# A change to a kernel

A Trainium2 kernel in raw Bass. Each change is traced through the code before it is run; then its result is given, and at the end why.

## The reference

~~~python
import numpy as np
import jax
import jax.numpy as jnp
def _softmax(x, axis=-1):
    return jax.nn.softmax(x, axis=axis)
def _gelu(x):
    return jax.nn.gelu(x, approximate=True)
def _silu(x):
    return jax.nn.silu(x)
def _sigmoid(x):
    return jax.nn.sigmoid(x)
def _layernorm(x, axis=-1, eps=1e-05):
    m = jnp.mean(x, axis=axis, keepdims=True)
    v = jnp.var(x, axis=axis, keepdims=True)
    return (x - m) / jnp.sqrt(v + eps)
def _scatter_add(tgt, idx, src, axis=0):
    return tgt.at[idx].add(src)
def _segment_sum(src, seg, n):
    return jax.ops.segment_sum(src, seg, n)
kernel_name = 'mk_sandwich_d1_jaxref_r8_87afa9'
def setup_inputs(seed: int=0):
    np.random.seed(seed)
    _w = jnp.asarray
    def _L0_attn_setup():
        import jax, jax.numpy as jnp
        import numpy as np
        from jax import lax
        D_MODEL = 128
        N_HEADS = 8
        D_HEAD = 64
        D_INNER = N_HEADS * D_HEAD
        B, T = (4, 512)
        LN_EPS = 1e-05
        NORM_EPS = 1e-12
        key = jax.random.key(seed)
        ks = jax.random.split(key, 6)
        s_proj = (2.0 / (D_MODEL + D_INNER)) ** 0.5
        x = jax.random.normal(ks[0], (B, T, D_MODEL), jnp.float32)
        Wq = jax.random.normal(ks[1], (D_MODEL, D_INNER), jnp.float32) * s_proj
        Wk = jax.random.normal(ks[2], (D_MODEL, D_INNER), jnp.float32) * s_proj
        Wv = jax.random.normal(ks[3], (D_MODEL, D_INNER), jnp.float32) * s_proj
        Wa = jax.random.normal(ks[4], (D_MODEL, D_INNER), jnp.float32) * s_proj
        ba = jnp.full((D_INNER,), 3.0, jnp.float32)
        Wo = jax.random.normal(ks[5], (D_INNER, D_MODEL), jnp.float32) * s_proj
        gamma = jnp.ones((D_MODEL,), jnp.float32)
        beta = jnp.zeros((D_MODEL,), jnp.float32)
        return {'x': x, 'Wq': Wq, 'Wk': Wk, 'Wv': Wv, 'Wa': Wa, 'ba': ba, 'Wo': Wo, 'gamma': gamma, 'beta': beta}
    _L0_attn_in = _L0_attn_setup()
    def _L0_ffn_setup():
        import jax, jax.numpy as jnp
        import numpy as np
        B, S, D = (1, 256, 128)
        E, K, F = (8, 2, 176)
        NS = 2
        SCALE = 2.5
        def _swiglu_mlp(x, wg, wu, wd):
            return jax.nn.silu(x @ wg) * (x @ wu) @ wd
        key = jax.random.key(seed)
        ks = jax.random.split(key, 8)
        s = 0.02
        return {'hidden_states': jax.random.normal(ks[0], (B, S, D), jnp.float32), 'gate_w': jax.random.normal(ks[1], (E, D), jnp.float32) * s, 'w_gate': jax.random.normal(ks[2], (E, D, F), jnp.float32) * s, 'w_up': jax.random.normal(ks[3], (E, D, F), jnp.float32) * s, 'w_down': jax.random.normal(ks[4], (E, F, D), jnp.float32) * s, 'sw_gate': jax.random.normal(ks[5], (D, F * NS), jnp.float32) * s, 'sw_up': jax.random.normal(ks[6], (D, F * NS), jnp.float32) * s, 'sw_down': jax.random.normal(ks[7], (F * NS, D), jnp.float32) * s}
    _L0_ffn_in = _L0_ffn_setup()
    _d = {'L0_attn_x': _L0_attn_in['x'], 'L0_attn_Wq': _L0_attn_in['Wq'], 'L0_attn_Wk': _L0_attn_in['Wk'], 'L0_attn_Wv': _L0_attn_in['Wv'], 'L0_attn_Wa': _L0_attn_in['Wa'], 'L0_attn_ba': _L0_attn_in['ba'], 'L0_attn_Wo': _L0_attn_in['Wo'], 'L0_attn_gamma': _L0_attn_in['gamma'], 'L0_attn_beta': _L0_attn_in['beta'], 'L0_ffn_gate_w': _L0_ffn_in['gate_w'], 'L0_ffn_w_gate': _L0_ffn_in['w_gate'], 'L0_ffn_w_up': _L0_ffn_in['w_up'], 'L0_ffn_w_down': _L0_ffn_in['w_down'], 'L0_ffn_sw_gate': _L0_ffn_in['sw_gate'], 'L0_ffn_sw_up': _L0_ffn_in['sw_up'], 'L0_ffn_sw_down': _L0_ffn_in['sw_down']}
    _x0 = _d['L0_attn_x']
    _d['L0_attn_x'] = jax.random.normal(jax.random.fold_in(jax.random.key(seed), 1), (8, 1024, 128), dtype=_x0.dtype)
    del _x0
    return _d
def reference(L0_attn_x, L0_attn_Wq, L0_attn_Wk, L0_attn_Wv, L0_attn_Wa, L0_attn_ba, L0_attn_Wo, L0_attn_gamma, L0_attn_beta, L0_ffn_gate_w, L0_ffn_w_gate, L0_ffn_w_up, L0_ffn_w_down, L0_ffn_sw_gate, L0_ffn_sw_up, L0_ffn_sw_down):
    def _L0_attn_ref(x, Wq, Wk, Wv, Wa, ba, Wo, gamma, beta):
        import jax, jax.numpy as jnp
        import numpy as np
        from jax import lax
        D_MODEL = 128
        N_HEADS = 8
        D_HEAD = 64
        D_INNER = N_HEADS * D_HEAD
        B, T = (4, 512)
        LN_EPS = 1e-05
        NORM_EPS = 1e-12
        Bx, Tx, _ = x.shape
        residual = x
        mu = jnp.mean(x, axis=-1, keepdims=True)
        var = jnp.var(x, axis=-1, keepdims=True)
        xn = (x - mu) / jnp.sqrt(var + LN_EPS) * gamma + beta
        def heads(y):
            return jnp.moveaxis(y.reshape(Bx, Tx, N_HEADS, D_HEAD), 1, 0)
        q = heads(xn @ Wq)
        k = heads(xn @ Wk)
        v = heads(xn @ Wv)
        alpha = jax.nn.sigmoid(heads(xn @ Wa + ba))
        knorm = jnp.linalg.norm(k, axis=-1, keepdims=True)
        k = k / jnp.maximum(knorm, NORM_EPS)
        def step(S, inp):
            q_t, k_t, v_t, a_t = inp
            S = a_t[..., None] * S + k_t[..., None] * v_t[..., None, :]
            o_t = jnp.einsum('bhji,bhj->bhi', S, q_t)
            return (S, o_t)
        S0 = jnp.zeros((Bx, N_HEADS, D_HEAD, D_HEAD), x.dtype)
        _, outs = lax.scan(step, S0, (q, k, v, alpha))
        out = jnp.moveaxis(outs, 0, 1).reshape(Bx, Tx, D_INNER) @ Wo
        return out + residual
    def _L0_ffn_ref(hidden_states, gate_w, w_gate, w_up, w_down, sw_gate, sw_up, sw_down):
        import jax, jax.numpy as jnp
        import numpy as np
        B, S, D = (1, 256, 128)
        E, K, F = (8, 2, 176)
        NS = 2
        SCALE = 2.5
        def _swiglu_mlp(x, wg, wu, wd):
            return jax.nn.silu(x @ wg) * (x @ wu) @ wd
        identity = hidden_states
        x = hidden_states.reshape(-1, hidden_states.shape[-1])
        T = x.shape[0]
        logits = x.astype(jnp.float32) @ gate_w.astype(jnp.float32).T
        scores = jax.nn.softmax(logits, axis=-1)
        topk_w, topk_i = jax.lax.top_k(scores, K)
        topk_w = topk_w / (topk_w.sum(-1, keepdims=True) + 1e-20) * SCALE
        combine = jnp.zeros((T, E), jnp.float32).at[jnp.arange(T)[:, None], topk_i].set(topk_w)
        g = jax.nn.silu(jnp.einsum('td,edf->etf', x, w_gate)) * jnp.einsum('td,edf->etf', x, w_up)
        expert_out = jnp.einsum('etf,efd->etd', g, w_down)
        y = jnp.einsum('te,etd->td', combine, expert_out).astype(x.dtype)
        y = y.reshape(identity.shape)
        return y + _swiglu_mlp(identity, sw_gate, sw_up, sw_down)
    x = L0_attn_x
    x = x + _layernorm(_L0_attn_ref(_layernorm(x, axis=-1), L0_attn_Wq, L0_attn_Wk, L0_attn_Wv, L0_attn_Wa, L0_attn_ba, L0_attn_Wo, L0_attn_gamma, L0_attn_beta), axis=-1)
    x = x + _layernorm(_L0_ffn_ref(_layernorm(x, axis=-1), L0_ffn_gate_w, L0_ffn_w_gate, L0_ffn_w_up, L0_ffn_w_down, L0_ffn_sw_gate, L0_ffn_sw_up, L0_ffn_sw_down), axis=-1)
    return x
_drawn_inputs = setup_inputs
def setup_inputs(seed=0):
    import zlib
    import numpy as np
    out = dict(_drawn_inputs(seed))
    spreads = {'L0_attn_ba': (3.0, 0.2), 'L0_attn_gamma': (1.0, 0.2), 'L0_attn_beta': (0.0, 0.1)}
    factors = {}
    for name, (base, spread) in spreads.items():
        noise = np.random.default_rng([zlib.crc32(name.encode()), seed]).standard_normal(out[name].shape)
        drawn = base * np.exp(spread * noise) if base else spread * noise
        out[name] = jnp.asarray(drawn.astype(out[name].dtype))
    for name, factor in factors.items():
        out[name] = (out[name] * factor).astype(out[name].dtype)
    return out
~~~

## The kernel

This version passes the check below. Parts that the changes do not touch are left out, as marked.

~~~python
import concourse.bass as bass
from concourse import mybir
from contextlib import ExitStack
F32 = mybir.dt.float32
F32R = mybir.dt.float32r
U32 = mybir.dt.uint32
ALU = mybir.AluOpType
ACT = mybir.ActivationFunctionType
AX = mybir.AxisListType
B, SEQ, D = 8, 1024, 128
H, DH = 8, 64
P = 128
NT = 4
# ... lines 14 to 28 left out
class AttentionSems:
    def __init__(self, sem):
        self.link = sem("link")
        self.var_ready = sem("var_ready")
        self.rstd_ready = sem("rstd_ready")
        self.wo_done = sem("wo_done")
        self.wo_read = sem("wo_read")
        self.proj_done = sem("proj_done")
        self.act_evac = sem("act_evac")
        self.sq_read = sem("sq_read")
        self.rn_ready = sem("rn_ready")
# ... lines 40 to 45 stand in the diff
        self.xh_ready = sem("xh_ready")
        self.xl_ready = sem("xl_ready")
        self.lv_done = sem("lv_done")
        self.merged = sem("merged")
        self.placed = sem("placed")
        self.q_up = sem("q_up")
        self.q_last = sem("q_last")
        self.k_up = sem("k_up")
        self.carried = sem("carried")
        self.kv_done = sem("kv_done")
        self.s_step = sem("s_step")
        self.within_done = sem("within_done")
        self.o_done = sem("o_done")
        self.ot_ready = sem("ot_ready")
# ... lines 60 to 66 stand in the diff
class MoeSems:
    def __init__(self, sem):
        self.link = sem("link")
        self.var_ready = sem("var_ready")
        self.rstd_ready = sem("rstd_ready")
        self.exp_in = sem("exp_in")
        self.exp_done = sem("exp_done")
        self.wh_ready = sem("wh_ready")
        self.routed = sem("routed")
        self.xhat_ready = sem("xhat_ready")
# ... lines 77 to 87 left out
        self.all = [self.link, self.var_ready, self.rstd_ready, self.exp_in, self.exp_done, self.wh_ready, self.routed,
                    self.xhat_ready, self.xt_done, self.ct_done, self.xtmp, self.xh_ready, self.g_done, self.silu_done,
# ... lines 90 to 92 left out
        self.engine, self.sem, self.n = engine, sem, 0
# ... lines 94 to 97 left out
class Norms:
    def __init__(self, nc, s, st, mv, ve, rs, half):
        self.nc, self.s, self.st, self.mv, self.ve, self.rs, self.half = nc, s, st, mv, ve, rs, half
    def statistics(self, link, lane, src):
        nc, s = self.nc, self.s
        for t in range(NT):
            last = nc.vector.bn_stats(self.st[:, lane, t, :], src(t))
        link(last)
        for t in range(NT):
            last = nc.vector.bn_aggr(self.mv[:, lane, t, :], self.st[:, lane, t, :])
        link(last)
        nc.vector.tensor_scalar(self.ve[:, lane, :], self.mv[:, lane, :, 1], LN_EPS, None, ALU.add).then_inc(s.var_ready, 1)
    def roots(self, pool, counted, lanes):
        pool.wait_ge(self.s.var_ready, counted)
        n, lanes = len(lanes) * NT, slice(lanes[0], lanes[-1] + 1)
        self.nc.gpsimd.tensor_tensor(self.rs[:, lanes, :].rearrange("p l t -> p (l t)"), self.ve[:, lanes, :].rearrange("p l t -> p (l t)"),
                                     self.half[:, 0:n], ALU.pow).then_inc(self.s.rstd_ready, 1)
    def apply(self, v, lane, n, src, dst):
        v.wait_ge(self.s.rstd_ready, n)
        for t in range(NT):
            last = self.nc.vector.tensor_scalar(dst(t), src(t), self.mv[:, lane, t, 0:1], self.rs[:, lane, t:t + 1], ALU.subtract, ALU.mult)
        return last
    def __call__(self, v, link, n, src, dst, lane=0):
        self.statistics(link, lane, src)
        return self.apply(v, lane, n, src, dst)
def build(nc, x, Wq, Wk, Wv, Wa, ba, Wo, gamma, beta, gate_w, w_gate, w_up, w_down, sw_gate, sw_up, sw_down,
# ... lines 124 to 127 left out
    with top:
        def sbuf(ctx, name, shape, dt=F32):
            return ctx.enter_context(nc.sbuf_tensor(name, shape, dt))
        def sem(name):
            return top.enter_context(nc.semaphore(name))
# ... lines 133 to 135 left out
        X = sbuf(top, "X", [P, NG * NT, D])
# ... lines 137 to 143 left out
        XHAT = sbuf(top, "XHAT", [P, NT, D])
        XH2 = sbuf(top, "XH2", [P, NT, D])
        OSUM = sbuf(top, "OSUM", [P, NT, D])
# ... lines 147 to 157 left out
        att = ExitStack()
        with att:
            WH = sbuf(att, "WH", [P, 4, H * DH], F32R)
            WL = sbuf(att, "WL", [P, 4, H * DH], F32R)
            WO = sbuf(att, "WO", [P, NP_, D])
            GW = sbuf(att, "GW", [P, E])
            BA = sbuf(att, "BA", [P, NP_])
# ... lines 165 to 170 stand in the diff
            KSQ = sbuf(att, "KSQ", [P, 2, GT])
            N2 = sbuf(att, "N2", [P, NT, H])
            RN = sbuf(att, "RN", [P, NT, H])
            AL = sbuf(att, "AL", [P, NP_, GT])
            TT = sbuf(att, "TT", [P, NP_, GT])
            V = sbuf(att, "V", [P, NT, H * DH])
            AT = sbuf(att, "AT", [P, 2, NT * 2, P])
            OT = sbuf(att, "OT", [P, NP_, GT])
            KTOK = sbuf(att, "KTOK", [P, 2, NT, P])
            S = sbuf(att, "S", [P, NP_, NT + 1, P])
            XT2 = sbuf(att, "XT2", [P, GT])
            RAW = Q[:, :, 0, :]
            L = [att.enter_context(nc.psum_tensor(f"L{i}", [P, 2 * NT * P], F32)) for i in range(2)]
            PJ = [att.enter_context(nc.psum_tensor(f"PJ{i}", [P, GT], F32)) for i in range(2)]
            OB = [att.enter_context(nc.psum_tensor(f"OB{i}", [P, GT], F32)) for i in range(2)]
            def take_input(act, s, got, slot):
                nc.scalar.activation(XTMP[:, :], got, ACT.Identity, scale=GB[:, 0:1], bias=GB[:, 1:2]).then_inc(s.xn_tmp, 1)
                act.wait_ge(s.xn_tmp, 1)
                nc.scalar.activation(XH[:, slot, :], XTMP[:, :], ACT.Copy).then_inc(s.xh_ready, 1)
            def input_remainder(pool, s, slot):
                pool.wait_ge(s.xh_ready, 1)
                nc.gpsimd.tensor_tensor(XL[:, slot, :], XTMP[:, :], XH[:, slot, :].bitcast(F32), ALU.subtract).then_inc(s.xl_ready, 1)
            def group_tile(g, t):
                if isinstance(g, int):
                    return X[:, g * NT + t, :]
                return X[:, bass.ds(g * NT + t, 1), :].rearrange("p o d -> p (o d)")
# ... lines 197 to 199 left out
            with nc.Block() as block:
# ... lines 201 to 217 left out
                def _(pool):
                    nc.gpsimd.memset(HALF[:, :], -0.5).then_inc(s.q_one, 1)
                    nc.gpsimd.memset(Q0[:, :, :, :], 0.0)
                    pool.wait_ge(s.q_one, 1)
                    norm = norms(s)
                    norm.roots(pool, 1, [0])
                    norm.roots(pool, 2, [0])
                    pool.wait_ge(s.act_evac, 1)
                    nc.gpsimd.tensor_tensor(WL[:, :, :], RAW, WH[:, :, :].bitcast(F32), ALU.subtract).then_inc(s.q_up, 1)
                    input_remainder(pool, s, 0)
                @block.scalar
                def _(act):
                    act.wait_ge(load_w, 4 * 16)
                    nc.scalar.activation(WH[:, :, :], RAW, ACT.Copy).then_inc(s.act_evac, 1)
# ... lines 232 to 234 left out
                def _(pe):
                    pe.wait_ge(load_c, 7 * 16)
                    pe.wait_ge(s.xhat_ready, 1)
                    for t in range(NT):
                        last = nc.tensor.transpose(OB[1][:, t * P:(t + 1) * P], XHAT[:, t, :], ident[:, :])
                    last.then_inc(s.xt_done, 1)
                @block.vector
                def _(v):
                    link, norm = Link(v, s.link), norms(s)
                    v.wait_ge(load_first, 16)
# ... lines 245 to 253 stand in the diff
            def attention_block(g, hf, start=False, first=False, final=False):
                s, other = A[hf], A[1 - hf]
                left_out = lambda it: first and it[0] in "xl" or final and (it in NEXT or it[0] == "t") or start and it not in NEXT
                items = [it for it in sum(FIRST, []) + BETWEEN + sum(SECOND, []) + END if not left_out(it)]
                at_item = {it: i for i, it in enumerate(items)}
                taken = [sum(1 for w, _ in items[:i + 1] if (w == "v") == (items[i][0] == "v")) for i in range(len(items))]
                taken_sem = lambda i: s.v_scaled if items[i][0] == "v" else s.act_evac
                evac = lambda *item: taken[at_item[item]]
# ... lines 262 to 266 left out
                with nc.Block() as block:
# ... lines 268 to 271 left out
                    def _(pe):
                        def item(kind, n):
                            if (kind, n) not in at_item:
                                return
                            i = at_item[kind, n]
                            bank = PJ[i % 2]
                            if i >= 2:
                                pe.wait_ge(taken_sem(i - 2), taken[i - 2])
                            x = 1 - hf if kind == "n" or kind in "kqa" and n >= NP_ else hf
                            if x != hf and not start:
                                pe.wait_ge(s.xl_ready, 1)
                            if kind in "kqa":
                                w, p = "qkva".index(kind), n % NP_
                                cols = slice(p * P, (p + 1) * P)
                                last = split3(bank[:, :], WH[:, w, cols], WL[:, w, cols], XH[:, x, :], XL[:, x, :])
                            elif kind in "nv":
                                w, toks = "qkva".index("k" if kind == "n" else "v"), slice(n * P, (n + 1) * P)
                                last = split3(bank[:, :], XH[:, x, toks], XL[:, x, toks], WH[:, w, :], WL[:, w, :])
                            elif kind in "xt":
                                ready, src = (s.xh2_ready, XH2) if kind == "x" else (s.xhat_ready, XHAT)
                                pe.wait_ge(ready, 1)
                                for t in range(NT):
                                    last = nc.tensor.transpose(bank[:, t * P:(t + 1) * P], src[:, t, :], ident[:, :])
                            elif kind == "l":
                                pe.wait_ge(s.act_evac, evac("x", 0))
                                for t in range(NT):
                                    last = nc.tensor.matmul(bank[:, t * E:(t + 1) * E], XT2[:, t * P:(t + 1) * P], GW[:, :],
                                                            start=True, stop=True)
                            else:
                                pe.wait_ge(s.k_up, up(n // 2, NL - 1, n % 2))
                                for t in range(NT):
                                    last = nc.tensor.transpose(bank[:, t * P:(t + 1) * P], K[:, n, t * P:(t + 1) * P], ident[:, :])
                            last.then_inc(s.proj_done, 1)
                        def level(c, l, i):
# ... lines 306 to 310 left out
                            elif l == 1:
                                if c:
                                    pe.wait_ge(s.q_one, i + 1)
                                pe.wait_ge(s.merged, mg(c, 0, i))
                            else:
# ... lines 316 to 319 left out
                                elif l >= BLOCKS + 2:
# ... lines 321 to 341 left out
                        def within_tiles(c, i):
# ... lines 343 to 345 left out
                            pe.wait_ge(s.v_scaled, NT)
                            if c:
                                pe.wait_ge(s.ot_ready, i + 1)
                            elif i == 0 and not first:
                                pe.wait_ge(s.wo_read, 1)
                            for t in range(NT):
                                for h in range(2):
                                    last = nc.tensor.matmul(OB[i][h * DH:(h + 1) * DH, t * P:(t + 1) * P],
                                                            V[:, t, (2 * p + h) * DH:(2 * p + h + 1) * DH],
                                                            AT[:, i, 2 * t + h, :], start=(t == 0),
                                                            stop=(hf == 0 and t == 0), skip_group_check=True)
# ... lines 357 to 364 left out
                        def from_states(c, i):
                            p = 2 * c + i
                            pe.wait_ge(s.q_last, p + 1)
                            for t in range(1 if hf == 0 else 0, NT):
                                if t:
                                    pe.wait_ge(s.s_step, p * NT + t)
                                else:
                                    pe.wait_ge(s.carried, 1)
                                for h in range(2):
                                    last = nc.tensor.matmul(OB[i][h * DH:(h + 1) * DH, t * P:(t + 1) * P],
                                                            S[:, p, t, h * DH:(h + 1) * DH], Q[:, p, h, t * P:(t + 1) * P],
                                                            start=False, stop=True, skip_group_check=True)
                            last.then_inc(s.o_done, 1)
                        if start:
                            for it in items:
                                item(*it)
                            return
                        for l in range(NL):
# ... lines 383 to 402 stand in the diff
                            within_tiles(1, i)
                            item("r", 2 + i)
                        for i in range(2):
                            key_values(1, i)
                        for i in range(2):
                            from_states(1, i)
                    @block.scalar
                    def _(act):
                        def item(kind, n):
                            if kind == "v" or (kind, n) not in at_item:
                                return
                            i = at_item[kind, n]
                            act.wait_ge(s.proj_done, i + 1)
                            bank = PJ[i % 2]
                            if kind == "k":
                                last = nc.scalar.activation(K[:, n % NP_, :], bank[:, :], ACT.Copy)
                            elif kind == "n":
                                if n >= 2:
                                    act.wait_ge(s.sq_read, n - 1)
                                last = nc.scalar.activation(KSQ[:, n % 2, :], bank[:, :], ACT.Square)
                            elif kind == "q":
                                if not start:
                                    act.wait_ge(s.lv_done, lv(n // 2 - 1, 0, n % 2))
                                    if n >= NP_:
                                        act.wait_ge(s.q_one, n - NP_ + 1)
                                for h in range(2):
                                    rows = slice(h * DH, (h + 1) * DH)
                                    last = nc.scalar.activation(Q0[rows, n % 2, h, :], bank[rows, :], ACT.Copy)
                            elif kind == "a":
                                p = n % NP_
                                last = nc.scalar.activation(AL[:, p, :], bank[:, :], ACT.Sigmoid, bias=BA[:, p:p + 1])
                            elif kind == "t":
                                take_input(act, s, bank[:, :], 1 - hf)
                                act.sem_inc(s.act_evac, 1)
                                return
                            elif kind == "x":
                                last = nc.scalar.activation(XT2[:, :], bank[:, :], ACT.Copy)
                            elif kind == "l":
                                last = nc.scalar.activation(group_of(LG, g - 1), bank[:, 0:NT * E].rearrange("p (t e) -> p t e", e=E), ACT.Copy)
                            else:
                                last = nc.scalar.activation(KTOK[:, n % 2, :, :].rearrange("p t k -> p (t k)"), bank[:, :], ACT.Copy)
                            last.then_inc(s.act_evac, 1)
                        def place(c, l):
                            sz = LEVELS[l]
                            for i in range(2):
                                act.wait_ge(s.lv_done, lv(c, l, i))
                                act.wait_ge(s.merged, mg(c, BLOCKS - 1, i))
                                for b in range(0, P, 2 * sz):
                                    at = BANK[l] * GT
                                    last = nc.scalar.activation(AT[b:b + sz, i, :, b + sz:b + 2 * sz],
                                                                L[i][b:b + sz, at:at + 2 * NT * sz].rearrange("p (n i) -> p n i", i=sz), ACT.Copy)
                                last.then_inc(s.placed, 1)
                        def take_outputs(c, i):
                            act.wait_ge(s.o_done, 2 * c + i + 1)
                            nc.scalar.activation(OT[:, 2 * c + i, :], OB[i][:, :], ACT.Copy).then_inc(s.ot_ready, 1)
                        def last_update(c, i):
                            p = 2 * c + i
                            act.wait_ge(s.lv_done, lv(c, NL - 1, i))
                            for t in range(NT):
                                q = Q[:, p, :, t * P + DH:(t + 1) * P]
                                last = nc.scalar.activation(q, q, ACT.Copy, scale=run_products(p, DH)[:, t, 0:1])
                            last.then_inc(s.q_last, 1)
                        if start:
                            for it in items:
# ... lines 467 to 491 stand in the diff
                    def _(pool):
                        def first_runs(p):
                            pool.wait_ge(s.act_evac, evac("a", p))
                            if p >= NP_ and not start:
                                pool.wait_ge(s.o_done, p - NP_ + 1)
                            nc.gpsimd.tensor_tensor(Q[:, p % NP_, :, :], Q0[:, p % 2, :, :],
                                                    AL[:, p % NP_, :].unsqueeze(1).broadcast_to([P, 2, GT]), ALU.mult).then_inc(s.q_one, 1)
                        def gate_products(c):
# ... lines 500 to 503 left out
                            for n, sz in enumerate((2, 4, 8, 16, 32, 64, 128)):
                                src = AL[:, pair, :] if sz == 2 else TT[:, pair, T_AT[sz // 2]:T_AT[sz // 2] + 2 * GT // sz]
                                src = src.rearrange("p n (m two) -> p n m two", two=2)
                                if n:
                                    pool.wait_ge(s.t_ready, before + n)
                                nc.gpsimd.tensor_tensor(TT[:, pair, T_AT[sz]:T_AT[sz] + GT // sz], src[:, :, :, 0],
                                                        src[:, :, :, 1], ALU.mult).then_inc(s.t_ready, 1)
                        def update(c, l, i):
                            p, sz = 2 * c + i, LEVELS[l]
                            pool.wait_ge(s.lv_done, lv(c, l, i))
                            if c and sz > 1:
                                pool.wait_ge(s.t_ready, l - 1)
                            q = Q[:, p, :, :].rearrange("p h (m two s) -> p h m two s", two=2, s=sz)[:, :, :, 1, :]
                            t = run_products(p, sz)[:, :, 0].unsqueeze(1).unsqueeze(3).broadcast_to([P, 2, GT // sz // 2, sz])
                            nc.gpsimd.tensor_tensor(q, q, t, ALU.mult).then_inc(s.q_up, 1)
                        def key_norms(t):
                            nc.gpsimd.tensor_tensor(RN[:, t, :], N2[:, t, :], HALF[:, 0:H], ALU.pow).then_inc(s.rn_ready, 1)
                        def prepare_next():
                            for p in (NP_, NP_ + 1):
                                first_runs(p)
                            gate_products(2)
                        if start:
# ... lines 526 to 550 stand in the diff
                    def _(v):
                        link, norm = Link(v, s.link), norms(s)
                        def squared_norms():
                            for t in range(NT):
                                v.wait_ge(s.act_evac, evac("n", t))
                                nc.vector.tensor_reduce(N2[:, t, :], KSQ[:, t % 2, :].rearrange("p (h d) -> p h d", d=DH), AX.X, ALU.add).then_inc(s.sq_read, 1)
                            v.wait_ge(s.sq_read, NT)
                            nc.vector.tensor_scalar(N2[:, :, :], N2[:, :, :], NORM_EPS ** 2, None, ALU.max)
                        def scale_values():
                            for t in range(NT):
                                v.wait_ge(s.rn_ready, t + 1)
                                i = at_item["v", t]
                                v.wait_ge(s.proj_done, i + 1)
                                nc.vector.tensor_tensor(V[:, t, :].rearrange("p (h d) -> p h d", d=DH),
                                                        PJ[i % 2][:, :].rearrange("p (h d) -> p h d", d=DH),
# ... lines 566 to 587 stand in the diff
                                    p = 2 * c + i
                                    v.wait_ge(s.lv_done, lv(c, l, i))
                                    if l:
                                        if c and sz > 1:
                                            v.wait_ge(s.t_ready, l - 1)
                                        k = K[:, p, :].rearrange("p (m two s) -> p m two s", two=2, s=sz)[:, :, 0, :]
                                        t = run_products(p, sz)[:, :, 1].unsqueeze(2).broadcast_to([P, GT // sz // 2, sz])
# ... lines 595 to 600 left out
                                    elif l < BLOCKS:
# ... lines 602 to 609 left out
                        def states(c):
                            for i in range(2):
                                p = 2 * c + i
                                v.wait_ge(s.kv_done, p + 1)
                                for t in range(NT):
# ... lines 615 to 617 left out
                                    if t == 0 and hf == 0:
# ... lines 619 to 626 left out
                        if hf:
                            nc.vector.tensor_copy(S[:, :, 0, :], S[:, :, NT, :]).then_inc(s.carried, 1)
                            v.wait_ge(s.carried, 1)
                        if first:
                            v.wait_ge(load_rest, 16)
                        if not final:
                            norm.statistics(link, 1, coming)
# ... lines 634 to 642 stand in the diff
                            squared_norms()
                        states(1)
            def run_products(p, sz):
                src = AL[:, p, :] if sz == 1 else TT[:, p, T_AT[sz]:T_AT[sz] + GT // sz]
                return src.rearrange("p (m two) -> p m two", two=2)
            def output_product(s):
                for t in range(NT):
# ... lines 650 to 653 left out
            def add_residual(v, s, hf):
                v.wait_ge(s.wo_done, 1)
                nc.vector.tensor_tensor(OSUM[:, :, :], OB[0][:, :].rearrange("p (t d) -> p t d", d=D), X1[:, 1 - hf, :, :], ALU.add).then_inc(s.wo_read, 1)
                v.wait_ge(s.wo_read, 1)
            def output_norm(v, link, norm, s, g):
                link(norm(v, link, 1, lambda t: OSUM[:, t, :], lambda t: OSUM[:, t, :]))
                x2 = group_of(X, g - 1)
                link(nc.vector.tensor_tensor(x2, x2, OSUM[:, :, :], ALU.add))
                norm(v, link, 2, lambda t: group_tile(g - 1, t), lambda t: XH2[:, t, :]).then_inc(s.xh2_ready, 1)
            attention_block(-1, 1, start=True)
            attention_block(0, 0, first=True)
# ... lines 665 to 667 left out
            attention_block(NG - 1, 1, final=True)
            with nc.Block() as block:
                s = A[0]
                @block.tensor
                def _(pe):
                    output_product(s)
                    pe.wait_ge(s.xh2_ready, 1)
# ... lines 675 to 686 left out
                def _(pool):
                    norm = norms(s)
                    norm.roots(pool, 1, [0])
                    norm.roots(pool, 2, [0])
                @block.scalar
                def _(act):
                    act.wait_ge(s.xt_done, 1)
                    nc.scalar.activation(XT2[:, :], PJ[0][:, :], ACT.Copy).then_inc(s.xt2_ready, 1)
                    act.wait_ge(s.proj_done, 1)
                    nc.scalar.activation(group_of(LG, NG - 1), PJ[1][:, 0:NT * E].rearrange("p (t e) -> p t e", e=E), ACT.Copy)
        moe = ExitStack()
        with moe:
# ... lines 699 to 702 left out
            WD = sbuf(moe, "WD", [P, NF, D])
# ... lines 704 to 719 left out
            def norm_next(v, link, norm, s, g, n):
                norm(v, link, n, lambda t: tile_of(g, t), lambda t: XHAT[:, t, :]).then_inc(s.xhat_ready, 1)
# ... lines 722 to 725 left out
            def transpose_next(pe, s, g, slot):
                pe.wait_ge(s.xhat_ready, 1)
                for t in range(NT):
                    last = nc.tensor.transpose(C[0][:, t * P:(t + 1) * P], XHAT[:, t, :], ident[:, :])
# ... lines 730 to 738 left out
            def take_next_act(act, s, slot):
                act.wait_ge(s.ct_done, 1)
                nc.scalar.activation(CT[:, slot, :], C[1][0:2 * E, :], ACT.Copy).then_inc(s.xh_ready, 1)
                act.wait_ge(s.xtmp, 1)
                nc.scalar.activation(XH[:, slot, :], XTMP[:, :], ACT.Copy).then_inc(s.xh_ready, 1)
# ... lines 744 to 746 left out
            with nc.Block() as block:
# ... lines 748 to 799 left out
                def _(act):
# ... lines 801 to 803 left out
                    nc.scalar.activation(SEL[:, :, :], SELR[:, :, :], ACT.Copy)
                    for i in range(2):
                        nc.scalar.activation(GUH[:, i, :], GUR[:, i, :], ACT.Copy).then_inc(s.wh_ready, 1)
                    take_next_act(act, s, 0)
                @block.gpsimd
                def _(pool):
                    norms(s).roots(pool, 1, [0])
# ... lines 811 to 818 left out
            def add_output(v, link, norm, s, g, hf):
                src = lambda t: Y[1 - hf][:, t * P:(t + 1) * P]
                link(norm(v, link, 1, src, lambda t: OSUM[:, t, :]))
                x2 = X[:, bass.ds((g - 1) * NT, NT), :] if not isinstance(g, int) else X[:, (g - 1) * NT:g * NT, :]
                nc.vector.tensor_tensor(x2, x2, OSUM[:, :, :], ALU.add).then_inc(s.x_final, 1)
# ... lines 824 to 830 left out
            def moe_block(g, hf, first=False, final=False):
                s, other = M[1 - hf], M[hf]
                with nc.Block() as block:
                    @block.sync
                    def _(sp):
                        clear(sp, other)
                        if not first:
                            store(sp, s, g)
                    @block.tensor
                    def _(pe):
                        def hidden(f):
# ... lines 842 to 845 left out
                            split3(G[f % 2][0:rows, :], GUH[:, 0, cols], GUL[:, 0, cols], XH[:, hf, :], XL[:, hf, :]).then_inc(s.g_done, 1)
                            if f >= 2:
                                pe.wait_ge(s.tu_done, f - 1)
                            last = split3(U[f % 2][0:rows, :], GUH[:, 1, cols], GUL[:, 1, cols], XH[:, hf, :], XL[:, hf, :])
                            if f < FT:
                                if f >= 2:
                                    pe.wait_ge(s.hg_done, f - 1)
                                last = nc.tensor.matmul(C[f % 2][:, :], SEL[:, f, :], CT[:, hf, :], start=True, stop=True)
                            last.then_inc(s.u_done, 1)
                        def down(f):
                            rows = FTILES[f][1]
                            pe.wait_ge(s.hg_done, f + 1)
                            for t in range(NT):
                                last = nc.tensor.matmul(Y[hf][:, t * P:(t + 1) * P], HG[0:rows, f % 2, t * P:(t + 1) * P], WD[0:rows, f, :],
                                                        start=(f == 0 and t == 0), stop=(f == NF - 1), skip_group_check=True)
                            last.then_inc(s.down_done, 1)
                        for f in range(NF):
                            hidden(f)
                            if f == FT + 1 and not final:
                                pe.wait_ge(s.hg_done, FT)
                                transpose_next(pe, s, g + 1, 1 - hf)
# ... lines 867 to 870 left out
                    def _(act):
# ... lines 872 to 876 left out
                        if not final:
                            take_next_act(act, s, 1 - hf)
                    @block.gpsimd
                    def _(pool):
                        norm = norms(s)
                        for n in range((0 if first else 1) + (0 if final else 1)):
                            norm.roots(pool, n + 1, [0])
                        if not final:
                            take_next_pool(pool, s, 1 - hf)
                    @block.vector
                    def _(v):
                        link, norm = Link(v, s.link), norms(s)
# ... lines 889 to 903 left out
                        for f in range(NF):
                            unit(f)
                            if f == 1 and not first:
                                add_output(v, link, norm, s, g, hf)
                            if f == 3 and not final:
                                src = CHL[:, bass.ds((g + 1) * NT, NT), :] if not isinstance(g, int) else CHL[:, (g + 1) * NT:(g + 2) * NT, :]
                                nc.vector.tensor_copy(CHT[:, :, :], src)
                                norm_next(v, link, norm, s, g + 1, 1 if first else 2)
                        if not final:
                            take_next_dve(v, s, 1 - hf)
            moe_block(0, 0, first=True)
# ... lines 915 to 917 left out
            moe_block(NG - 1, 1, final=True)
            with nc.Block() as block:
# ... lines 920 to 924 left out
                def _(pool):
                    norms(s).roots(pool, 1, [0])
# ... lines 927 to 946 left out
def kernel(**inputs):
# ... lines 948 to 957 left out
    out = nc.dram_tensor("out_0", (B, SEQ, D), F32, kind="ExternalOutput").ap()
# ... lines 959 to 961 left out
~~~

## The check

Each version is built for the chip and then run in the instruction-level simulator with its race detector on. The run must end, and the outputs must be finite and agree with the reference within bounds. A version can fail by a data race, a semaphore race, a deadlock, NaN or inf, wrong values, a read of memory that it has not written, or a refusal by the build. The simulator fills memory that was never written with NaN and refuses most reads of bytes that still belong to an earlier tile.

## Change 1, to the kernel above

~~~diff
--- before.py
+++ after.py
@@ -40,6 +40,7 @@
         self.v_scaled = sem("v_scaled")
         self.q_one = sem("q_one")
         self.t_ready = sem("t_ready")
+        self.x1_ready = sem("x1_ready")
         self.xhat_ready = sem("xhat_ready")
         self.xt_done = sem("xt_done")
         self.xn_tmp = sem("xn_tmp")
@@ -60,7 +61,7 @@
         self.xh2_ready = sem("xh2_ready")
         self.xt2_ready = sem("xt2_ready")
         self.all = [self.link, self.var_ready, self.rstd_ready, self.wo_done, self.wo_read, self.proj_done, self.act_evac,
-                    self.sq_read, self.rn_ready, self.v_scaled, self.q_one, self.t_ready, self.xhat_ready,
+                    self.sq_read, self.rn_ready, self.v_scaled, self.q_one, self.t_ready, self.x1_ready, self.xhat_ready,
                     self.xt_done, self.xn_tmp, self.xh_ready, self.xl_ready, self.lv_done, self.merged, self.placed, self.q_up, self.q_last, self.k_up,
                     self.carried, self.kv_done, self.s_step, self.within_done, self.o_done, self.ot_ready,
                     self.xh2_ready, self.xt2_ready]
@@ -165,6 +166,7 @@
             GB = sbuf(att, "GB", [P, 2])
             MASK = sbuf(att, "MASK", [P, 4, P], U32)
             X1 = sbuf(att, "X1", [P, 2, NT, D])
+            X1N = sbuf(att, "X1N", [P, NT, D])
             Q0 = sbuf(att, "Q0", [P, 2, 2, GT])
             Q = sbuf(att, "Q", [P, NP_, 2, GT])
             K = sbuf(att, "K", [P, NP_, GT])
@@ -245,9 +247,9 @@
                     x1 = lambda t: X1[:, 0, t, :]
                     link(norm(v, link, 1, lambda t: group_tile(0, t), x1))
                     norm(v, link, 2, x1, lambda t: XHAT[:, t, :]).then_inc(s.xhat_ready, 1)
-            FIRST = [[("k", 2)], [], [("q", 2)], [("a", 2)], [("k", 3)], [("q", 3)], [("a", 3)], [("v", t) for t in range(NT)]]
-            BETWEEN = [("r", 0), ("r", 1)]
-            SECOND = [[("x", 0)], [("t", 0)], [("l", 0)], [("k", 4)], [("q", 4)], [("a", 4)], [("k", 5)], [("q", 5), ("a", 5)]]
+            FIRST = [[], [("k", 2), ("q", 2)], [("a", 2)], [("k", 3)], [("q", 3)], [("a", 3)], [("v", 0)], [("v", 1), ("v", 2), ("v", 3)]]
+            BETWEEN = [("r", 0), ("r", 1), ("t", 0)]
+            SECOND = [[("x", 0)], [("l", 0)], [("k", 4)], [("q", 4)], [("a", 4)], [("k", 5)], [("q", 5)], [("a", 5)]]
             END = [("n", t) for t in range(NT)] + [("r", 2), ("r", 3)]
             NEXT = [it for its in SECOND for it in its if it[0] in "kqa"] + END[:NT]
             NL = len(LEVELS)
@@ -383,20 +385,21 @@
                             both(0, l)
                             for it in FIRST[l]:
                                 item(*it)
-                            if l == 1 and not first:
+                            if l == 0 and not first:
                                 output_product(s)
-                        for it in BETWEEN:
+                        for it in BETWEEN[:2]:
                             item(*it)
                         for i in range(2):
                             within_tiles(0, i)
                         for i in range(2):
                             key_values(0, i)
+                        item(*BETWEEN[2])
                         for l in range(NL):
                             both(1, l)
                             for it in SECOND[l]:
                                 item(*it)
-                            if l in (1, 2):
-                                from_states(0, l - 1)
+                            if l < 2:
+                                from_states(0, l)
                         for t in range(NT):
                             item("n", t)
                         for i in range(2):
@@ -467,25 +470,32 @@
                                 item(*it)
                             return
                         for l in range(NL):
+                            if l == 2 and not final:
+                                act.wait_ge(s.x1_ready, 1)
+                                if not first:
+                                    act.wait_ge(s.wo_read, 1)
+                                nc.scalar.activation(X1[:, 1 - hf, :, :], X1N[:, :, :], ACT.Copy)
                             if l >= BLOCKS:
                                 place(0, l)
                             for it in FIRST[l]:
                                 item(*it)
-                        for it in BETWEEN:
+                        for it in BETWEEN[:2]:
                             item(*it)
                         for i in range(2):
                             last_update(0, i)
+                        item(*BETWEEN[2])
                         for l in range(NL):
                             if l >= BLOCKS:
                                 place(1, l)
                             for it in SECOND[l]:
                                 item(*it)
-                            if l in (1, 2):
-                                take_outputs(0, l - 1)
-                        for it in END:
+                            if l < 2:
+                                take_outputs(0, l)
+                        for it in END[:NT]:
                             item(*it)
                         for i in range(2):
                             last_update(1, i)
+                            item("r", 2 + i)
                         for i in range(2):
                             take_outputs(1, i)
                     @block.gpsimd
@@ -526,25 +536,28 @@
                             prepare_next()
                             return
                         norm = norms(s)
-                        for t in range(NT - 1):
+                        key_norms(0)
+                        if not final:
+                            norm.roots(pool, 1, [1])
+                        for t in range(1, NT - 1):
                             key_norms(t)
-                        lanes = ([] if first else [0]) + ([] if final else [1])
                         for l in range(1, NL - 1):
                             for i in range(2):
                                 update(0, l, i)
                             if l == 1:
+                                norm.roots(pool, (0 if first else 1) + (0 if final else 2), ([] if first else [0]) + ([] if final else [1]))
+                            if l == 2:
                                 key_norms(NT - 1)
-                            if l == 3:
-                                norm.roots(pool, len(lanes), lanes)
                         first_runs(2)
-                        norm.roots(pool, 2 * len(lanes), lanes)
+                        if not first:
+                            norm.roots(pool, 2 if final else 4, [0])
                         first_runs(3)
                         gate_products(1)
+                        if not final:
+                            input_remainder(pool, s, 1 - hf)
                         for l in range(1, NL - 1):
                             for i in range(2):
                                 update(1, l, i)
-                            if l == 1 and not final:
-                                input_remainder(pool, s, 1 - hf)
                         if not final:
                             prepare_next()
                     @block.vector
@@ -566,22 +579,25 @@
                                                         RN[:, t, :].unsqueeze(2).broadcast_to([P, H, DH]), ALU.mult).then_inc(s.v_scaled, 1)
                         x2, xh2 = lambda t: group_tile(g - 1, t), lambda t: XH2[:, t, :]
                         attended = lambda t: OSUM[:, t, :]
-                        coming, x1 = lambda t: group_tile(g + 1, t), lambda t: X1[:, 1 - hf, t, :]
+                        coming, x1 = lambda t: group_tile(g + 1, t), lambda t: X1N[:, t, :]
+                        second = 1 if final else 2
                         def beside(l):
+                            if not final:
+                                if l == 0:
+                                    norm.apply(v, 1, 1, coming, x1).then_inc(s.x1_ready, 1)
+                                    v.wait_ge(s.x1_ready, 1)
+                                    norm.statistics(link, 1, x1)
+                                elif l == 6:
+                                    norm.apply(v, 1, second, x1, lambda t: XHAT[:, t, :]).then_inc(s.xhat_ready, 1)
                             if not first:
-                                if l == 1:
+                                if l == 0:
                                     add_residual(v, s, hf)
                                     norm.statistics(link, 0, attended)
                                 elif l == 4:
-                                    link(norm.apply(v, 0, 1, attended, attended))
+                                    link(norm.apply(v, 0, second, attended, attended))
+                                elif l == 5:
                                     link(nc.vector.tensor_tensor(group_of(X, g - 1), group_of(X, g - 1), OSUM[:, :, :], ALU.add))
-                                elif l == 5:
                                     norm.statistics(link, 0, x2)
-                            if not final:
-                                if l == 5:
-                                    link(norm.apply(v, 1, 1, coming, x1))
-                                elif l == 6:
-                                    norm.statistics(link, 1, x1)
                         def levels(c):
                             for l, sz in enumerate(LEVELS):
                                 for i in range(2):
@@ -634,9 +650,7 @@
                         levels(0)
                         scale_values()
                         if not first:
-                            norm.apply(v, 0, 2, x2, xh2).then_inc(s.xh2_ready, 1)
-                        if not final:
-                            norm.apply(v, 1, 2, x1, lambda t: XHAT[:, t, :]).then_inc(s.xhat_ready, 1)
+                            norm.apply(v, 0, second + 1, x2, xh2).then_inc(s.xh2_ready, 1)
                         states(0)
                         levels(1)
                         if not final:
~~~

### Trace

1. The diff, in order.
 - New semaphore `x1_ready`, in both sets and in `self.all`.
 - New buffer `X1N` [P, NT, D].
 - Item tables: `k2` moves to level 1, the `v` items spread over levels 6 and 7, `t` moves into `BETWEEN`, and the `SECOND` items shift up one level.
 - PE: `output_product` at level 0, `t` after `key_values(0, i)`, `from_states(0, l)` at levels 0 and 1.
 - ACT: a copy X1N -> X1 at level 2, `t` after `last_update(0, i)`, `take_outputs(0, l)` at levels 0 and 1, `r2`/`r3` interleaved with `last_update(1, i)`.
 - Pool: three `roots` calls, `key_norms(3)` later, `input_remainder` before `update(1, ...)`.
 - DVE: norms rescheduled, new `second`.

2. Does every `var_ready`/`rstd_ready` count match in a middle block? DVE: `statistics(link, 1, coming)` gives var 1. At l=0, apply lane 1 waits rstd 1, then `statistics(link, 1, x1)` gives var 2 and attended gives var 3. At l=4 apply lane 0 waits rstd 2, at l=5 x2 gives var 4, at l=6 apply lane 1 waits rstd 2, and the last apply waits rstd 3. Pool: `roots(1,[1])`, `roots(1+2=3,[0,1])`, `roots(4,[0])` give rstd 1, 2, 3. They match.

3. First block: var 1, then var 2 at l=0. Pool runs `roots(1,[1])` and `roots(2,[1])`; the applies wait rstd 1 and 2. Final block: `second` is 1, var is 1 at l=0 and 2 at l=5; pool runs `roots(1,[0])` and `roots(2,[0])`; the applies wait 1 and 2. Both ends agree.

4. Can a root be overwritten while read, or VE be rewritten under the pool? `statistics(link, 1, x1)` rewrites MV and VE lane 1 after `v.wait_ge(s.x1_ready, 1)`, which the last lane-1 apply increments; rstd 1 was already met, so the pool's read of VE is over. The second `roots` rewrites RS lanes 0-1 only after var 3, which follows that completion. The third writes `rs[:, 0:1]` after var 4, which follows the `link` on the l=4 apply; the l=6 apply reads lane 1 only. VE lane 0 is rewritten at l=5, after rstd 2. No overlap remains.

5. X1N and same-engine hazards. The Trainium skill, in "VectorE: DVE Perf Modes", warns that the DRAIN between two Vector instructions does not make a read after a write safe. X1N is written by the l=0 apply, whose increment is awaited before `bn_stats` reads it. XHAT's apply at l=6 comes later. The l=5 add into X is linked before `statistics(link, 0, x2)`; OSUM from l=4 is linked before that add.

6. The ACT copy into `X1[:, 1 - hf]`. In block g that slot holds group g-1, read by `add_residual`. ACT waits `x1_ready` 1 and, unless first, `wo_read` 1, which is the increment of that very read. Block g+1 reads the other slot, which holds g. The preamble fills `X1[:, 0]` and the first block fills `X1[:, 1]`. In the final block nothing is copied and nothing needs to be. Each new value has its source in time.

7. Can the level-2 wait on ACT close a cycle? `x1_ready` needs rstd 1, which the pool issues after only `key_norms(0)`; N2 was finished in the previous block. `wo_read` needs `wo_done`, from `output_product` after `both(0, 0)`. At level 1 ACT evacuates k2 and q2; besides its projection, q2 waits only `lv_done` of level 0. Pool's second `roots` stands after `update(0, 1, i)`, and DVE reaches var 3 at l=0 without it. No cycle.

8. OB[0] and OT. `output_product` writes OB[0] one level earlier; its earlier reader was `take_outputs` in the preceding block. `within_tiles(0, 0)` waits `wo_read`, so OB[0] is free. OT is rewritten after `o_done`, which PE issues after the product. The product's own left-out lines are not needed for this order.

9. The PJ ring in a middle block. Indices: k2=0, q2=1, a2=2, k3=3, q3=4, a3=5, v0..v3=6..9, r0=10, r1=11, t=12, x=13, l=14, k4=15. At l=7 PE issues `both(0, 7)`, then v1, v2; v2 waits `v_scaled` 1, so DVE must finish `levels(0)`, which needs only level 7's matmuls already issued and rn 1. r0 waits `v_scaled` 3, t waits r0's evacuation. ACT serves r0, r1, t, x, l in the same order, so `evac` counts are right. The end is n0..n3, r2, r3 on both engines.

10. `act.sem_inc(s.act_evac, 1)` after `take_input`: is the bank released too early, now in another place? The PJ read is the first activation, and `act.wait_ge(s.xn_tmp, 1)` precedes the increment, so the bank read is complete.

11. Earlier `t`: PE waits `xhat_ready`, issued at l=6 before `scale_values`. XH slot 1-hf has no reader among k2..v3, which use hf. Pool's `input_remainder` now blocks `update(1, 1, i)`, but `t` precedes `both(1, 0)` on PE and needs only v_scaled, r0 and c=0 work, none of it pool's c=1 updates. k4 still waits `xl_ready` 1.

12. Overwrites by the shifted SECOND items. k4 writes K[:, 0] after r0 and r1 transposed it, and PE completes in order. q4 waits `lv_done` of (1,0,0) and `q_one` 1, so Q0 slot 0 has been read by `first_runs(2)`; q5 needs `q_one` 2. a4 writes AL[:, 0], last read at sz=1 in c=0. `first_runs(4)` waits `o_done` 1.

13. Level 0 and 1 outputs: PE x waits `xh2_ready`, which DVE issues before `states(0)`; then `from_states(0, 0)` waits `q_last` 1 and `s_step`. PE l waits x's evacuation, which ACT does before `take_outputs(0, 0)`. `last_update(1, 1)` between r2 and r3 waits only `lv_done` already issued. No wait points backwards.

14. Legality: an ACT copy of F32 SBUF and a Pool `pow` on SBUF operands are legal. X1N adds 2 KiB per partition; the growth is small.

15. The riskiest new access is the ACT write into X1 beside the DVE residual read; `act.wait_ge(s.wo_read, 1)` closes it. The remaining doubt is the left-out level and gate lines. No fault was found; a pass is forecast.

Verdict before the run: it passes the check (chance of passing: 84 in 100).

### Result

The version passed the check.

## Why change 1 passed

A near version gave wrong values:

~~~text
output 0 (8, 1024, 128): relative error 3.957e-01 (under 2e-2 is asked for); farthest at (0, 763, 103): 2.383274555206299 for -3.0892248153686523
~~~

From that version to this one:

~~~diff
--- before.py
+++ after.py
@@ -41,4 +41,5 @@
         self.q_one = sem("q_one")
         self.t_ready = sem("t_ready")
+        self.x1_ready = sem("x1_ready")
         self.xhat_ready = sem("xhat_ready")
         self.xt_done = sem("xt_done")
@@ -61,5 +62,5 @@
         self.xt2_ready = sem("xt2_ready")
         self.all = [self.link, self.var_ready, self.rstd_ready, self.wo_done, self.wo_read, self.proj_done, self.act_evac,
-                    self.sq_read, self.rn_ready, self.v_scaled, self.q_one, self.t_ready, self.xhat_ready,
+                    self.sq_read, self.rn_ready, self.v_scaled, self.q_one, self.t_ready, self.x1_ready, self.xhat_ready,
                     self.xt_done, self.xn_tmp, self.xh_ready, self.xl_ready, self.lv_done, self.merged, self.placed, self.q_up, self.q_last, self.k_up,
                     self.carried, self.kv_done, self.s_step, self.within_done, self.o_done, self.ot_ready,
@@ -166,4 +167,5 @@
             MASK = sbuf(att, "MASK", [P, 4, P], U32)
             X1 = sbuf(att, "X1", [P, 2, NT, D])
+            X1N = sbuf(att, "X1N", [P, NT, D])
             Q0 = sbuf(att, "Q0", [P, 2, 2, GT])
             Q = sbuf(att, "Q", [P, NP_, 2, GT])
@@ -469,4 +471,9 @@
                             return
                         for l in range(NL):
+                            if l == 2 and not final:
+                                act.wait_ge(s.x1_ready, 1)
+                                if not first:
+                                    act.wait_ge(s.wo_read, 1)
+                                nc.scalar.activation(X1[:, 1 - hf, :, :], X1N[:, :, :], ACT.Copy)
                             if l >= BLOCKS:
                                 place(0, l)
@@ -573,10 +580,11 @@
                         x2, xh2 = lambda t: group_tile(g - 1, t), lambda t: XH2[:, t, :]
                         attended = lambda t: OSUM[:, t, :]
-                        coming, x1 = lambda t: group_tile(g + 1, t), lambda t: X1[:, 1 - hf, t, :]
+                        coming, x1 = lambda t: group_tile(g + 1, t), lambda t: X1N[:, t, :]
                         second = 1 if final else 2
                         def beside(l):
                             if not final:
                                 if l == 0:
-                                    link(norm.apply(v, 1, 1, coming, x1))
+                                    norm.apply(v, 1, 1, coming, x1).then_inc(s.x1_ready, 1)
+                                    v.wait_ge(s.x1_ready, 1)
                                     norm.statistics(link, 1, x1)
                                 elif l == 6:
~~~

It could most easily have broken at slot `X1[:, 1 - hf]`. In middle block g that slot still holds the normed input of group g-1, the residual that `add_residual` reads. The same slot must receive group g+1 before the block ends.

The near version set `x1` to `X1[:, 1 - hf, t, :]` and ran `link(norm.apply(v, 1, 1, coming, x1))` at `l == 0`. The `if not first` branch with `add_residual(v, s, hf)` comes after it in the same `beside(0)`. So `OSUM` became the attention output of g-1 plus the residual of g+1. The accesses were ordered, so the symptom is finite wrong values: relative error 3.957e-01. The message names no buffer, but the differing lines do essentially nothing else.

Here DVE writes `X1N`. ACT copies it into `X1[:, 1 - hf, :, :]` only after `act.wait_ge(s.x1_ready, 1)` and, unless first, `act.wait_ge(s.wo_read, 1)`. The latter is incremented by the residual add itself, so the old value is consumed first. The cycle check also closes: `wo_read` needs PE's `output_product` after `both(0, 0)`, DVE's level-0 work and, for the lane-1 apply ahead of the residual add, Pool's `roots(1, [1])` after `key_norms(0)`.

The deciding rule is from the code: a slot's old value must be read before the next group's value replaces it.

The trace in hindsight. The forecast was right. Step 6 decided it: it named the slot's old content, its reader and the `wo_read` wait; step 7 showed that wait closes no cycle. The semaphore counts of steps 2 and 3 and the item indices of step 9 recount correctly.

Step 1 is false in "the `SECOND` items shift up one level": `x` stays at level 0 and `a5` at level 7; `l` through `q5` move up one, and `t` leaves. Nothing later used the wrong form. Step 12 is loose in "after `r0` and `r1` transposed it": item `r` reads `K[:, n, ...]`, so only `r0` transposes `K[:, 0]` and `r1` transposes `K[:, 1]`; the order it argues for stands.

Steps 8 and 15 lean on left-out lines, the product's body and the level and gate waits. The pass settles that doubt for the simulated run; a chip was not run.

To carry over. When a norm is moved earlier and writes a double-buffered slot, check which group's value the slot still holds and whether its last reader comes first in the new order; a completion wait on an ordered but too early write does not protect the old value.
